# A change to a kernel

A Trainium2 kernel in Tile. Each change is traced through the code before it is run; then its result is given, and at the end why.

## The inputs

The reference program's inputs, by name, type and shape:

~~~text
L0_attn_x: float32 [16, 256, 128]
L0_attn_wq1: float32 [16, 128, 8]
L0_attn_wk1: float32 [16, 128, 8]
L0_attn_wq2: float32 [16, 128, 8]
L0_attn_wk2: float32 [16, 128, 8]
L0_attn_wv: float32 [16, 128, 8]
L0_attn_ln_gamma: float32 [128]
L0_attn_ln_beta: float32 [128]
L0_attn_lamb: float32 []
L0_ffn_gate_w: float32 [128, 8]
L0_ffn_gate_b: float32 [8]
L0_ffn_sw1: float32 [1, 128, 256]
L0_ffn_sb1: float32 [1, 256]
L0_ffn_sw2: float32 [1, 128, 128]
L0_ffn_sb2: float32 [1, 128]
L0_ffn_rw1: float32 [8, 128, 256]
L0_ffn_rb1: float32 [8, 256]
L0_ffn_rw2: float32 [8, 128, 128]
L0_ffn_rb2: float32 [8, 128]
L1_attn_Wq: float32 [128, 128]
L1_attn_Wk: float32 [128, 128]
L1_attn_Wv: float32 [128, 128]
L1_attn_Wo: float32 [128, 128]
L1_ffn_Wg: float32 [128, 8]
L1_ffn_bg: float32 [8]
L1_ffn_W1: float32 [8, 128, 512]
L1_ffn_b1: float32 [8, 512]
L1_ffn_W2: float32 [8, 256, 128]
L1_ffn_b2: float32 [8, 128]
~~~

## The kernel

This version passes the check below. Parts that the changes do not touch are left out, as marked.

~~~python
from contextlib import ExitStack
import concourse.bass as bass
import concourse.tile as tile
from concourse import mybir
from concourse.masks import make_identity
# ... lines 6 to 11 stand in the diff
PSUM = bass.MemoryType.PSUM
P = 128
EPS = 1e-5
MASKED = -1e30
@with_exitstack
def kernel_body(ctx: ExitStack, tc: tile.TileContext, a: dict, out: bass.AP):
    nc = tc.nc
    x_in = a["L0_attn_x"]
    B, T, C = x_in.shape
    H, _, D = a["L0_attn_wq1"].shape
    E = a["L0_ffn_gate_w"].shape[1]
    TB = 512
    NCH = TB // P
    BPB = TB // T
    NBLK = B * T // TB
    NT = T // P
    G = H // 4
    F0 = a["L0_ffn_rw2"].shape[1]
    F1 = a["L1_ffn_W2"].shape[1]
# ... lines 31 to 44 stand in the diff
        return psb.tile([P, 2, 512], FP, tag="big", name=name)
    def small(name):
        return pss.tile([P, 512], FP, tag="small", name=name)
    x_flat = x_in.flatten_outer_dims().rearrange("(n c p) d -> n p c d", c=NCH, p=P)
    out_flat = out.flatten_outer_dims().rearrange("(n c p) d -> n p c d", c=NCH, p=P)
    xs = []
    for n in range(NBLK):
        xt = xp.tile([P, NCH, C], FP, name=f"x{n}")
        nc.sync.dma_start(out=xt, in_=x_flat[n])
        xs.append(xt)
    ident = const.tile([P, P], FP, name="ident")
    make_identity(nc, ident)
    def bcast_row(src, n, name):
# ... lines 58 to 104 stand in the diff
        mv = lnp.tile([P, NCH, 2], FP, tag="mv", name=f"mv_{key}")
        for c in range(nchunk):
            nc.vector.bn_stats(st[:, c, :], src[:, c, :])
            nc.vector.bn_aggr(mv[:, c, :], st[:, c, :])
        rstd = lnp.tile([P, NCH], FP, tag="rstd", name=f"rstd_{key}")
        nc.vector.tensor_scalar(rstd[:, :nchunk], mv[:, :nchunk, 1], EPS, None, ALU.add)
        nc.gpsimd.tensor_tensor(rstd[:, :nchunk], rstd[:, :nchunk], mhalf[:, :nchunk], ALU.pow)
        for c in range(nchunk):
# ... lines 113 to 270 stand in the diff
            self.causal = layer == 1
            self.W = 2 if layer == 0 else 1
            if self.causal:
                self.by_s = [(0, 0, T), (T, P, P)]
                self.by_t = [(0, 0, P), (P, 0, T)]
                self.cols = 3 * P
            else:
# ... lines 278 to 284 stand in the diff
                for g in range(G):
                    group = {"key": f"{seq['key']}_{g}"}
                    for w in range(self.W):
                        u = {"key": f"{group['key']}_{w}", "g": g, "w": w}
                        args = (seq, group, u)
                        yield [self.maxima(*args), self.weights(*args), self.sums(*args)]
        def begin_sequence(self, seq):
            wv = wv_0 if self.layer == 0 else wv_1
            seq["x"] = self.xnT[:, seq["bb"] * T : (seq["bb"] + 1) * T]
            va = vaug[turn["v"] % NV]
            turn["v"] += 1
            pv = small(f"pv_{seq['key']}")
            for c in range(NT):
                nc.tensor.matmul(
                    pv[:, c * P : (c + 1) * P], lhsT=seq["x"][:, c * P : (c + 1) * P], rhs=wv,
                    start=True, stop=True,
                )
            nc.vector.tensor_copy(
                va[:, :, :, 0:D], pv[:, : NT * P].rearrange("p (c h d) -> p c h d", h=H, d=D)
            )
            seq["v"] = va
            seq["o"] = atp.tile([P, self.W, NT, H, D + 1], FP, tag="oall", name=f"oall_{seq['key']}")
        def begin_group(self, seq, group, g):
            wq, wk = (wq_0, wk_0) if self.layer == 0 else (wq_1, wk_1)
            q = atp.tile([P, self.W, T], FP, tag="q", bufs=3, name=f"q_{group['key']}")
            k = atp.tile([P, self.W, T], FP, tag="k", bufs=3, name=f"k_{group['key']}")
            for w in range(self.W):
                pq = small(f"pq_{group['key']}_{w}")
                nc.tensor.matmul(pq[:, 0:T], lhsT=wq[:, w, g, :], rhs=seq["x"], start=True, stop=True)
                nc.tensor.matmul(pq[:, T : 2 * T], lhsT=wk[:, w, g, :], rhs=seq["x"], start=True, stop=True)
                nc.scalar.copy(q[:, w, :], pq[:, 0:T])
                nc.scalar.activation(k[:, w, :], pq[:, T : 2 * T], AF.Identity, bias=k_ones)
            group["q"], group["k"] = q, k
        def scores(self, name, jp, stationary, moving, w, blocks, mask):
            sc = big(name)
# ... lines 320 to 324 left out
            for c, (col, first, size) in enumerate(blocks):
                for jj in range(2):
                    s = slice(32 * (2 * jp + jj), 32 * (2 * jp + jj) + 32)
                    nc.tensor.matmul(
                        sc[:, jj, col : col + size],
                        lhsT=stationary[s, w, c * P : (c + 1) * P],
                        rhs=moving[s, w, first : first + size],
# ... lines 332 to 334 left out
        def maxima(self, seq, group, u):
            if u["g"] == 0 and u["w"] == 0:
                self.begin_sequence(seq)
# ... lines 338 to 342 left out
            for jp in range(2):
# ... lines 344 to 346 left out
                if self.causal:
                    for c, (col, first, size) in enumerate(self.by_t):
                        nc.vector.tensor_reduce(
                            mp[:, c, 2 * jp : 2 * jp + 2, D : D + 1],
                            sc[:, :, col : col + size], AX.X, ALU.max, negate=True,
                        )
                else:
                    nc.vector.tensor_reduce(
                        mp[:, :, 2 * jp : 2 * jp + 2, D].rearrange("p c j -> p j c"),
                        sc.rearrange("p j (c s) -> p j c s", s=T), AX.X, ALU.max, negate=True,
                    )
                yield
        def weights(self, seq, group, u):
            q, k, w = group["q"], group["k"], u["w"]
            pm = small(f"pm_{u['key']}")
            for c in range(NT):
                nc.tensor.transpose(
                    pm[:, c * P : (c + 1) * P], u["m"][:, c].rearrange("p j s -> p (j s)"), ident
                )
            nc.vector.tensor_tensor(q[:, w, :], pm[:, :T], q[:, w, :], ALU.add)
            yield
            ex = atp.tile([P, 4, self.cols], FP, tag="ex", name=f"ex_{u['key']}")
            u["ex"] = ex
            for jp in range(2):
                sc = self.scores(f"ss_{u['key']}_{jp}", jp, k, q, w, self.by_s, masks["st"])
                nc.scalar.activation(
                    ex[:, 2 * jp : 2 * jp + 2, :], sc[:, :, : self.cols], AF.Exp, scale=ATT_SCALE
                )
                yield
        def sums(self, seq, group, u):
            g, w, W = u["g"], u["w"], self.W
            if w == 0:
                group["av"] = small(f"av_{group['key']}")
            av = group["av"]
            for c, (col, first, size) in enumerate(self.by_s):
                for j in range(4):
                    nc.tensor.matmul(
                        av[32 * j : 32 * j + 32, w * T + first : w * T + first + size],
                        lhsT=seq["v"][:, c, 4 * g + j, :],
                        rhs=u["ex"][:, j, col : col + size],
                        start=(c == 0), stop=(c == NT - 1),
                    )
            yield
# ... lines 390 to 392 left out
            nc.scalar.copy(avs, av[:, : W * T])
            yield
            po = small(f"po_{group['key']}")
            for i in range(W * NT):
                nc.tensor.transpose(po[:, i * P : (i + 1) * P], avs[:, i * P : (i + 1) * P], ident)
            nc.vector.tensor_copy(
                seq["o"][:, :, :, 4 * g : 4 * g + 4, :].rearrange("p w c j d -> p (w c) j d"),
                po[:, : W * T].rearrange("p (i j s) -> p i j s", j=4, s=32)[:, :, :, 0 : D + 1],
            )
            yield
            if g == G - 1:
# ... lines 404 to 409 stand in the diff
            rden = atp.tile([P, N, 1], FP, tag="rden", name=f"rden_{key}")
            nc.vector.reciprocal(rden, flat[:, :, D : D + 1])
            if self.layer == 0:
                nc.vector.tensor_scalar(rden[:, N // 2 :], rden[:, N // 2 :], lamb, None, ALU.mult)
            pr = atp.tile([P, N, D], FP, tag="pr", name=f"pr_{key}")
            nc.vector.tensor_tensor(pr, flat[:, :, 0:D], rden.to_broadcast([P, N, D]), ALU.mult)
            if self.layer == 0:
                o = atp.tile([P, NT, C], FP, tag="o", name=f"o_{key}")
                nc.gpsimd.tensor_tensor(
                    o.rearrange("p c d -> p (c d)"),
                    pr[:, : N // 2].rearrange("p n d -> p (n d)"),
                    pr[:, N // 2 :].rearrange("p n d -> p (n d)"), ALU.subtract,
                )
                normalized(o, NT, o, key)
                nc.gpsimd.tensor_tensor(o, o, gamma.unsqueeze(1).to_broadcast([P, NT, C]), ALU.mult)
                nc.gpsimd.tensor_tensor(o, o, beta.unsqueeze(1).to_broadcast([P, NT, C]), ALU.add)
                nc.gpsimd.tensor_tensor(xtok, xtok, o, ALU.add)
            else:
                prc = pr.rearrange("p (c h) d -> p c (h d)", c=NT)
                pt = small(f"pt_{key}")
                for c in range(NT):
                    nc.tensor.transpose(pt[:, c * P : (c + 1) * P], prc[:, c, :], ident)
                oT = atp.tile([P, T], FP, tag="oT", name=f"aoT_{key}")
                nc.scalar.copy(oT, pt[:, :T])
                py = small(f"py_{key}")
                for c in range(NT):
                    nc.tensor.matmul(
                        py[:, c * P : (c + 1) * P], lhsT=oT[:, c * P : (c + 1) * P], rhs=wo_1,
                        start=True, stop=True,
                    )
                nc.vector.tensor_tensor(
# ... lines 441 to 453 stand in the diff
        for i, raw in enumerate(srcs):
            nc.gpsimd.tensor_copy(t[:, i, :, :, 0:D], raw.rearrange("c (g j d) -> c g j d", j=4, d=D))
        return t.rearrange("c i g j s -> c i g (j s)")
    def raw_heads(name):
        return load(a[name].rearrange("h c d -> c h d"), [P, H, D], name).rearrange("c h d -> c (h d)")
    wq_0 = strips([raw_heads("L0_attn_wq1"), raw_heads("L0_attn_wq2")], "wq_0")
    wk_0 = strips([raw_heads("L0_attn_wk1"), raw_heads("L0_attn_wk2")], "wk_0")
    wv_0 = raw_heads("L0_attn_wv")
    gamma = bcast_row(a["L0_attn_ln_gamma"], C, "gamma")
    beta = bcast_row(a["L0_attn_ln_beta"], C, "beta")
    lamb = const.tile([P, 1], FP, name="lamb")
    nc.scalar.dma_start(out=lamb, in_=a["L0_attn_lamb"].partition_broadcast(P))
    keep = const.tile([P, 1], FP, name="keep")
# ... lines 467 to 481 stand in the diff
    wo_1 = load(a["L1_attn_Wo"], [P, C], "Wo")
    ones_row = const.tile([P, 4, 32], FP, name="ones_row")
    nc.gpsimd.memset(ones_row, 0.0)
    nc.gpsimd.memset(ones_row[:, :, D : D + 1], 1.0)
    one1 = const.tile([P, P], FP, name="one1")
    nc.gpsimd.memset(one1, 1.0)
    k_ones = const.tile([P, 1], FP, name="k_ones")
    ps = small("k_ones_ps")
    nc.tensor.matmul(
        ps[:, 0:1], lhsT=ones_row[0:1].rearrange("p j s -> p (j s)"), rhs=one1[0:1, 0:1],
        start=True, stop=True,
    )
    nc.vector.tensor_copy(k_ones, ps[:, 0:1])
    ident_bf = const.tile([P, P], BF, name="ident_bf")
    nc.vector.tensor_copy(ident_bf, ident)
    masks = {}
    for name, row, col in (("ts", 1, -1), ("st", -1, 1)):
        m32 = const.tile([P, 3, P], FP, tag="m32", name=f"m32_{name}")
        nc.gpsimd.memset(m32, 0.0)
        for blk in (0, 2):
            nc.gpsimd.affine_select(
                out=m32[:, blk, :], in_=m32[:, blk, :], pattern=[[col, P]], compare_op=ALU.is_ge,
                fill=MASKED, base=0, channel_multiplier=row,
            )
        m = const.tile([P, 3 * P], BF, name=f"mask_{name}")
        nc.vector.tensor_copy(m, m32.rearrange("p b t -> p (b t)"))
        masks[name] = m
    NV, NM = 2, 3
    vaug, mpad = [], []
    for i in range(NV):
        t = const.tile([P, NT, H, 32], FP, name=f"vaug{i}")
        nc.gpsimd.memset(t, 0.0)
        nc.gpsimd.memset(t[:, :, :, D : D + 1], 1.0)
        vaug.append(t)
    for i in range(NM):
# ... lines 517 to 523 stand in the diff
        if unit is not None:
            under_way.append(unit)
            stages.append(unit.pop(0))
        parts = [s for s in reversed(stages) if s is not None]
# ... lines 528 to 540 stand in the diff
    "L0_ffn_sw1", "L0_ffn_sb1", "L0_ffn_sw2", "L0_ffn_sb2", "L0_ffn_rw1", "L0_ffn_rb1",
    "L0_ffn_rw2", "L0_ffn_rb2", "L1_attn_Wq", "L1_attn_Wk", "L1_attn_Wv", "L1_attn_Wo",
    "L1_ffn_Wg", "L1_ffn_bg", "L1_ffn_W1", "L1_ffn_b1", "L1_ffn_W2", "L1_ffn_b2",
]
def kernel(**inputs):
    import numpy as _np
    import concourse.bacc as _bacc
    import concourse.tile as _tile
    from concourse import mybir as _mybir
# ... lines 550 to 552 left out
    for name in _INS:
        arr = _np.ascontiguousarray(inputs[name])
        arrays[f"in_{name}_dram"] = arr
        args[name] = nc.dram_tensor(
            f"in_{name}_dram", arr.shape, _mybir.dt.from_np(arr.dtype), kind="ExternalInput"
        ).ap()
    shape = inputs["L0_attn_x"].shape
    out = nc.dram_tensor("out_0_dram", shape, _mybir.dt.from_np(_np.dtype("float32")), kind="ExternalOutput").ap()
# ... lines 561 to 564 left out
~~~

## The check

Each version is built for the chip and then run in the instruction-level simulator with its race detector on. The run must end, and the outputs must be finite and agree with the reference within bounds. A version can fail by a data race, a semaphore race, a deadlock, NaN or inf, wrong values, a read of memory that it has not written, or a refusal by the build. The simulator fills memory that was never written with NaN and refuses most reads of bytes that still belong to an earlier tile. Tile gives a tile its slot at its first write; tiles of one tag take their slots in the order in which the code first writes them, while other ready work may be reordered; a deadlock over slots is found when the kernel is built.

## Change 1, to the kernel above

~~~diff
--- before.py
+++ after.py
@@ -6,6 +6,7 @@
 from concourse._compat import with_exitstack
 FP = mybir.dt.float32
 BF = mybir.dt.bfloat16
+I32 = mybir.dt.int32
 AF = mybir.ActivationFunctionType
 ALU = mybir.AluOpType
 AX = mybir.AxisListType
@@ -31,14 +32,21 @@
     K1 = F1 // P
     ATT_SCALE = float(D) ** -0.5
     assert C == P and H * D == P and F0 == P and T == 2 * P and 2 * T == TB
+    HB = NBLK // 2
+    HCH = HB * NCH
+    TS = 2 * P
+    NTILE = 2 * HB * TB // TS + E - 1
+    NSLOT = NTILE * TS
+    BIG = 1 << 14
+    assert NSLOT < BIG
     const = ctx.enter_context(tc.tile_pool(name="const", bufs=1))
     wp = ctx.enter_context(tc.tile_pool(name="weights", bufs=1))
     xp = ctx.enter_context(tc.tile_pool(name="x", bufs=1))
     lnp = ctx.enter_context(tc.tile_pool(name="ln", bufs=2))
-    gatep = ctx.enter_context(tc.tile_pool(name="gate", bufs=2))
+    gatep = ctx.enter_context(tc.tile_pool(name="gate", bufs=1))
     ffp = ctx.enter_context(tc.tile_pool(name="ffn", bufs=3))
     atp = ctx.enter_context(tc.tile_pool(name="attn", bufs=2))
-    dram = ctx.enter_context(tc.tile_pool(name="dram", bufs=2, space=bass.MemoryType.DRAM))
+    dram = ctx.enter_context(tc.tile_pool(name="dram", bufs=1, space=bass.MemoryType.DRAM))
     psb = ctx.enter_context(tc.tile_pool(name="psb", bufs=2, space=PSUM))
     pss = ctx.enter_context(tc.tile_pool(name="pss", bufs=4, space=PSUM))
     def big(name):
@@ -58,47 +66,105 @@
         t = const.tile([P, n], FP, name=name)
         nc.scalar.dma_start(out=t, in_=src.partition_broadcast(P))
         return t
-    gate_w0 = wp.tile([P, E], FP, name="gate_w0")
-    nc.scalar.dma_start(out=gate_w0, in_=a["L0_ffn_gate_w"])
-    gate_b0 = bcast_row(a["L0_ffn_gate_b"], E, "gate_b0")
     def load(src, shape, name):
         t = wp.tile(shape, FP, name=name)
         nc.scalar.dma_start(out=t, in_=src)
         return t
-    w1_0 = [load(a["L0_ffn_sw1"][0], [P, 2 * F0], "sw1")]
-    w2_0 = [load(a["L0_ffn_sw2"][0], [P, C], "sw2")]
-    for e in range(E):
-        w1_0.append(load(a["L0_ffn_rw1"][e], [P, 2 * F0], f"rw1_{e}"))
-        w2_0.append(load(a["L0_ffn_rw2"][e], [P, C], f"rw2_{e}"))
-    b2_0 = wp.tile([E + 1, C], FP, name="b2_0")
-    nc.scalar.dma_start(out=b2_0[0:E, :], in_=a["L0_ffn_rb2"])
-    nc.scalar.dma_start(out=b2_0[E : E + 1, :], in_=a["L0_ffn_sb2"])
-    def hidden_bias(parts, name):
-        rows = sum(p.shape[0] for p in parts)
+    gate_w = [load(a["L0_ffn_gate_w"], [P, E], "gate_w0"), load(a["L1_ffn_Wg"], [P, E], "gate_w1")]
+    gate_b = [bcast_row(a["L0_ffn_gate_b"], E, "gate_b0"), bcast_row(a["L1_ffn_bg"], E, "gate_b1")]
+    sw1 = load(a["L0_ffn_sw1"][0], [P, 2 * F0], "sw1")
+    sw2 = load(a["L0_ffn_sw2"][0], [P, C], "sw2")
+    def hidden_bias(src, rows, name):
         raw = wp.tile([rows, P], FP, name=name + "_raw")
-        r = 0
-        for p in parts:
-            nc.scalar.dma_start(out=raw[r : r + p.shape[0], :], in_=p)
-            r += p.shape[0]
+        nc.scalar.dma_start(out=raw, in_=src)
         ps = small(name + "_ps")
         nc.tensor.transpose(ps[:, :rows], raw, ident[:rows, :rows])
         t = wp.tile([P, rows], FP, name=name)
         nc.vector.tensor_copy(t, ps[:, :rows])
         return t
-    b1_0 = hidden_bias(
-        [
-            a["L0_ffn_sb1"].rearrange("e (k f) -> (e k) f", f=P),
-            a["L0_ffn_rb1"].rearrange("e (k f) -> (e k) f", f=P),
-        ],
-        "b1_0",
-    )
+    sb1 = hidden_bias(a["L0_ffn_sb1"].rearrange("e (k f) -> (e k) f", f=P), 2, "sb1")
+    sb2 = bcast_row(a["L0_ffn_sb2"][0], C, "sb2")
+    nc.vector.tensor_scalar(sb2, sb2, 0.5, None, ALU.mult)
+    W1C = [2 * F0, 2 * F1]
+    KF = [1, K1]
+    WC = [2 * F0 + C + C + 2, 2 * F1 + K1 * C + C + 2 * K1]
+    wcat = []
+    srcs = [
+        (a["L0_ffn_rw1"], a["L0_ffn_rw2"], a["L0_ffn_rb2"], a["L0_ffn_rb1"]),
+        (a["L1_ffn_W1"], a["L1_ffn_W2"], a["L1_ffn_b2"], a["L1_ffn_b1"]),
+    ]
+    def gather_weights(layer):
+        w1, w2, b2, b1 = srcs[layer]
+        wc = dram.tile([E * P, WC[layer]], FP, name=f"wcat{layer}")
+        col = W1C[layer]
+        nc.scalar.dma_start(out=wc[:, 0:col], in_=w1.rearrange("e p f -> (e p) f"))
+        v = wc.rearrange("(e p) f -> e p f", p=P)
+        for k in range(KF[layer]):
+            nc.scalar.dma_start(out=v[:, :, col : col + C], in_=w2[:, k * P : (k + 1) * P, :])
+            col += C
+        nc.scalar.dma_start(
+            out=v[:, :, col : col + C], in_=b2.unsqueeze(1).to_broadcast([E, P, C])
+        )
+        col += C
+        nk = 2 * KF[layer]
+        b1t = hidden_bias(b1.rearrange("e (k f) -> (e k) f", f=P), E * nk, f"b1_{layer}")
+        nc.scalar.dma_start(
+            out=wc[:, col : col + nk].rearrange("(e p) k -> p e k", p=P),
+            in_=b1t.rearrange("p (e k) -> p e k", k=nk),
+        )
+        wcat.append(wc)
+    gather_weights(0)
+    zero = const.tile([P, 1, C], FP, name="zero")
+    nc.gpsimd.memset(zero, 0.0)
+    slots_x, slots_y = [], []
+    for h in range(2):
+        sx = dram.tile([NSLOT, C], FP, name=f"slots_x{h}")
+        nc.scalar.dma_start(
+            out=sx.rearrange("(p i) d -> p i d", p=P),
+            in_=zero.to_broadcast([P, NSLOT // P, C]),
+        )
+        slots_x.append(sx)
+        slots_y.append(dram.tile([NSLOT, C], FP, name=f"slots_y{h}"))
     mhalf = const.tile([P, NCH], FP, name="mhalf")
     nc.gpsimd.memset(mhalf, -0.5)
+    ones = const.tile([P, P], FP, name="ones")
+    nc.gpsimd.memset(ones, 1.0)
     earlier = const.tile([P, E, E], FP, name="earlier")
     nc.gpsimd.memset(earlier, 1.0)
     nc.gpsimd.affine_select(
         out=earlier, in_=earlier, pattern=[[1, E], [-1, E]], compare_op=ALU.is_gt,
         fill=0.0, base=0, channel_multiplier=0,
+    )
+    before = const.tile([P, P], FP, name="before")
+    nc.gpsimd.memset(before, 1.0)
+    nc.gpsimd.affine_select(
+        out=before, in_=before, pattern=[[1, P]], compare_op=ALU.is_gt,
+        fill=0.0, base=0, channel_multiplier=-1,
+    )
+    same = const.tile([P, E], FP, name="same")
+    nc.vector.tensor_reduce(
+        same, ident.rearrange("p (c e) -> p e c", e=E), AX.X, ALU.add
+    )
+    sums_ce = const.tile([P, HCH * E + E], FP, name="sums_ce")
+    nc.vector.tensor_copy(
+        sums_ce[:, : HCH * E].rearrange("p (c e) -> p c e", e=E),
+        same.unsqueeze(1).to_broadcast([P, HCH, E]),
+    )
+    nc.vector.tensor_copy(sums_ce[:, HCH * E :], same)
+    nc.gpsimd.affine_select(
+        out=sums_ce[:, : HCH * E], in_=sums_ce[:, : HCH * E], pattern=[[E, HCH], [0, E]],
+        compare_op=ALU.is_gt, fill=0.0, base=0, channel_multiplier=-1,
+    )
+    NK = HB * TB // TS
+    full = const.tile([P, E, NK], FP, name="full")
+    nc.gpsimd.iota(
+        full, pattern=[[0, E], [TS, NK]], base=0, channel_multiplier=0,
+        allow_small_or_imprecise_dtypes=True,
+    )
+    number = const.tile([P, NTILE, E], FP, name="number")
+    nc.gpsimd.iota(
+        number, pattern=[[1, NTILE], [0, E]], base=0, channel_multiplier=0,
+        allow_small_or_imprecise_dtypes=True,
     )
     def normalized(src, nchunk, dst, key):
         st = lnp.tile([P, NCH, 6], FP, tag="st", name=f"st_{key}")
@@ -113,158 +179,297 @@
             nc.vector.tensor_scalar(
                 dst[:, c, :], src[:, c, :], mv[:, c, 0:1], rstd[:, c : c + 1], ALU.subtract, ALU.mult
             )
-    def normalized_T(n, key):
-        xn = lnp.tile([P, NCH, C], FP, tag="xn", name=f"xn_{key}")
+    def normalized_T(n, key, tag, bufs):
+        xn = lnp.tile([P, NCH, C], FP, tag="xn" + tag, bufs=bufs[0], name=f"xn_{key}")
         normalized(xs[n], NCH, xn, key)
         ps = small(f"xnT_ps_{key}")
         for c in range(NCH):
             nc.tensor.transpose(ps[:, c * P : (c + 1) * P], xn[:, c, :], ident)
-        xnT = lnp.tile([P, TB], FP, tag="xnT", bufs=3, name=f"xnT_{key}")
+        xnT = lnp.tile([P, TB], FP, tag="xnT" + tag, bufs=bufs[1], name=f"xnT_{key}")
         nc.scalar.copy(xnT, ps)
-        return xnT
-    def gates(xnT, gate_w, gate_b, layer, key):
-        rows = E + 1 if layer == 0 else E
-        ps = small(f"lg_ps_{key}")
-        for c in range(NCH):
-            nc.tensor.matmul(
-                ps[:, c * E : (c + 1) * E], lhsT=xnT[:, c * P : (c + 1) * P], rhs=gate_w,
-                start=True, stop=True,
-            )
-        lg = gatep.tile([P, NCH, E], FP, tag="lg", name=f"lg_{key}")
-        nc.vector.tensor_tensor(
-            lg, ps[:, : NCH * E].rearrange("p (c e) -> p c e", e=E),
-            gate_b.unsqueeze(1).to_broadcast([P, NCH, E]), ALU.add,
-        )
-        mx = gatep.tile([P, NCH, 1], FP, tag="mx", name=f"mx_{key}")
-        nc.vector.tensor_reduce(mx, lg, AX.X, ALU.max)
-        ex = gatep.tile([P, NCH, E], FP, tag="ex", name=f"ex_{key}")
-        nc.vector.tensor_tensor(ex, lg, mx.to_broadcast([P, NCH, E]), ALU.subtract)
-        nc.scalar.activation(ex, ex, AF.Exp)
-        sm = gatep.tile([P, NCH, 1], FP, tag="sm", name=f"sm_{key}")
-        nc.vector.tensor_reduce(sm, ex, AX.X, ALU.add)
-        nc.vector.reciprocal(sm, sm)
-        other = lg.unsqueeze(2).to_broadcast([P, NCH, E, E])
-        own = lg.unsqueeze(3).to_broadcast([P, NCH, E, E])
-        gt = gatep.tile([P, NCH, E, E], FP, tag="gt", name=f"gt_{key}")
-        eq = gatep.tile([P, NCH, E, E], FP, tag="eq", name=f"eq_{key}")
-        nc.vector.tensor_tensor(gt, other, own, ALU.is_gt)
-        nc.vector.tensor_tensor(eq, other, own, ALU.is_equal)
-        nc.gpsimd.tensor_tensor(
-            eq, eq, earlier.unsqueeze(1).to_broadcast([P, NCH, E, E]), ALU.mult
-        )
-        nc.vector.tensor_tensor(gt, gt, eq, ALU.add)
-        rank = gatep.tile([P, NCH, E], FP, tag="rank", name=f"rank_{key}")
-        nc.vector.tensor_reduce(rank, gt, AX.X, ALU.add)
-        nc.vector.scalar_tensor_tensor(ex, rank, 1.5, ex, ALU.is_lt, ALU.mult)
-        cw = gatep.tile([P, NCH, E + 1], FP, tag="cw", name=f"cw_{key}")
-        nc.vector.tensor_tensor(cw[:, :, 0:E], ex, sm.to_broadcast([P, NCH, E]), ALU.mult)
-        if layer == 0:
-            nc.gpsimd.memset(cw[:, :, E : E + 1], 1.0)
-        else:
-            top = gatep.tile([P, NCH, 1], FP, tag="top", name=f"top_{key}")
-            nc.vector.tensor_reduce(top, cw[:, :, 0:E], AX.X, ALU.add)
-            nc.vector.tensor_scalar(top, top, 1e-6, None, ALU.add)
-            nc.vector.reciprocal(top, top)
+        return xn, xnT
+    SYNC = mybir.DependencyInfo(mybir.DependencyClass.Sync, mybir.DependencyReason.DATA)
+    WAIT = object()
+    done_of = [0] * NBLK
+    class FFN:
+        def __init__(self, layer, which, h, last=False):
+            self.layer, self.h, self.last = layer, h, last
+            self.after = 3 * layer + 2 * which
+            self.computed = False
+            self.key = f"f{layer}{which}_{h}"
+            self.blocks = range(h * HB, (h + 1) * HB)
+            self.sx, self.sy = slots_x[h], slots_y[h]
+        def dispatch(self):
+            key, layer = self.key, self.layer
+            lg = gatep.tile([P, HCH, E], FP, tag="lg", bufs=3, name=f"lg_{key}")
+            self.xn, self.xnT = [], []
+            for i, n in enumerate(self.blocks):
+                while done_of[n] < self.after:
+                    yield WAIT
+                xn, xnT = normalized_T(n, f"{key}_{n}", "f", (6, 8))
+                self.xn.append(xn)
+                self.xnT.append(xnT)
+                yield
+                ps = small(f"lg_ps_{key}_{n}")
+                for c in range(NCH):
+                    nc.tensor.matmul(
+                        ps[:, c * E : (c + 1) * E], lhsT=xnT[:, c * P : (c + 1) * P],
+                        rhs=gate_w[layer], start=True, stop=True,
+                    )
+                nc.vector.tensor_tensor(
+                    lg[:, i * NCH : (i + 1) * NCH, :],
+                    ps[:, : NCH * E].rearrange("p (c e) -> p c e", e=E),
+                    gate_b[layer].unsqueeze(1).to_broadcast([P, NCH, E]), ALU.add,
+                )
+                yield
+            while turn["routing"]:
+                yield WAIT
+            turn["routing"] = True
+            s3, s1 = [P, HCH, E], [P, HCH, 1]
+            def tmp(name, shape=s3, bufs=None):
+                return gatep.tile(shape, FP, tag=name, name=f"{name}_{key}", bufs=bufs)
+            s4 = [P, HCH, E, E]
+            other, own = lg.unsqueeze(2).to_broadcast(s4), lg.unsqueeze(3).to_broadcast(s4)
+            gt, eq = tmp("gt", s4, 1), tmp("eq", s4, 1)
+            nc.vector.tensor_tensor(eq, other, own, ALU.is_equal)
+            nc.gpsimd.tensor_tensor(eq, eq, earlier.unsqueeze(1).to_broadcast(s4), ALU.mult)
+            nc.vector.tensor_tensor(gt, other, own, ALU.is_gt)
+            yield
+            mx, ex = tmp("mx", s1), tmp("ex")
+            nc.vector.tensor_reduce(mx, lg, AX.X, ALU.max)
+            nc.vector.tensor_tensor(ex, lg, mx.to_broadcast(s3), ALU.subtract)
+            nc.scalar.activation(ex, ex, AF.Exp)
+            nc.vector.tensor_tensor(gt, gt, eq, ALU.add)
+            rank = tmp("rank")
+            nc.vector.tensor_reduce(rank, gt, AX.X, ALU.add)
+            taken = tmp("taken")
+            nc.vector.tensor_scalar(taken, rank, 1.5, None, ALU.is_lt)
+            yield
+            tk = taken.rearrange("p c e -> p (c e)")
+            ps = small(f"cnt_ps_{key}")
+            nc.tensor.matmul(ps[:, 0:1], lhsT=tk, rhs=ones[:, 0:1], start=True, stop=True)
+            cnt = tmp("cnt", [P, 1])
+            nc.vector.tensor_copy(cnt, ps[:, 0:1])
+            cntb = tmp("cntb", [P, P])
+            nc.vector.tensor_scalar(cntb, ones, cnt, None, ALU.mult)
+            yield
+            N = HCH * E
+            pos = small(f"pos_ps_{key}")
+            nc.tensor.matmul(pos[:, : N + E], lhsT=cntb, rhs=sums_ce, start=True, stop=False)
+            nc.tensor.matmul(pos[:, :N], lhsT=before, rhs=tk, start=False, stop=True)
+            total = tmp("total", [P, E, 1])
+            nc.vector.tensor_copy(total[:, :, 0], pos[:, N : N + E])
+            part = tmp("part", [P, E, NK])
+            nc.vector.tensor_tensor(part, total.to_broadcast([P, E, NK]), full, ALU.is_gt)
+            tiles = tmp("tiles", [P, E])
+            nc.vector.tensor_reduce(tiles, part, AX.X, ALU.add)
+            yield
+            part2 = tmp("part2", [P, E, E])
             nc.vector.tensor_tensor(
-                cw[:, :, 0:E], cw[:, :, 0:E], top.to_broadcast([P, NCH, E]), ALU.mult
-            )
-        psT = small(f"cwT_ps_{key}")
-        for c in range(NCH):
-            nc.tensor.transpose(psT[:rows, c * P : (c + 1) * P], cw[:, c, 0:rows], ident)
-        cwT = gatep.tile([E + 1, TB], FP, tag="cwT", bufs=3, name=f"cwT_{key}")
-        nc.scalar.copy(cwT[:rows], psT[:rows])
-        kept = dram.tile([E + 1, TB], FP, tag="cw", bufs=3, name=f"cwD_{key}")
-        nc.sync.dma_start(out=kept[:rows], in_=cwT[:rows])
-        return cwT, kept
-    def finish_ffn(n, acc, key):
-        oT = ffp.tile([P, TB], FP, tag="oT", bufs=2, name=f"oT_{key}")
-        nc.scalar.copy(oT, acc)
-        ps = small(f"o_ps_{key}")
-        for c in range(NCH):
-            nc.tensor.transpose(ps[:, c * P : (c + 1) * P], oT[:, c * P : (c + 1) * P], ident)
-        nc.vector.scalar_tensor_tensor(
-            xs[n].rearrange("p c d -> p (c d)"), ps, 0.5, xs[n].rearrange("p c d -> p (c d)"),
-            ALU.mult, ALU.add,
-        )
-    def glu(hidden, lhs_act, lhs_lin, xnT, func, bias_act, bias_lin, key):
-        nc.tensor.matmul(hidden[:, 0, :], lhsT=lhs_act, rhs=xnT, start=True, stop=True)
-        nc.tensor.matmul(hidden[:, 1, :], lhsT=lhs_lin, rhs=xnT, start=True, stop=True)
-        s = ffp.tile([P, TB], FP, tag="s", name=f"s_{key}")
-        nc.scalar.activation(s, hidden[:, 0, :], func, bias=bias_act)
-        h = ffp.tile([P, TB], FP, tag="h", name=f"h_{key}")
-        nc.vector.scalar_tensor_tensor(h, hidden[:, 1, :], bias_lin, s, ALU.add, ALU.mult)
-        return h
-    AHEAD = 3
-    class FFN:
-        def __init__(self, layer, which, n, last=False):
-            self.layer, self.n, self.last = layer, n, last
-            self.key = f"f{layer}{which}_{n}"
-        def prepare(self):
-            gate_w, gate_b = (gate_w0, gate_b0) if self.layer == 0 else (gate_w1, gate_b1)
-            self.rows = E + 1 if self.layer == 0 else E
-            self.xnT = normalized_T(self.n, self.key)
-            self.cwT, self.cwD = gates(self.xnT, gate_w, gate_b, self.layer, self.key)
-            self.spread = {}
-            for e in range(AHEAD):
-                self.load_spread(e)
-        def load_spread(self, e):
-            if e < E:
-                cwb = ffp.tile([P, TB], FP, tag="cwb", bufs=2 * AHEAD + 2, name=f"cwb_{self.key}_{e}")
-                nc.sync.dma_start(out=cwb, in_=self.cwD[e : e + 1, :].to_broadcast([P, TB]))
-                self.spread[e] = cwb
+                part2, earlier, tiles.unsqueeze(1).to_broadcast([P, E, E]), ALU.mult
+            )
+            first = tmp("first", [P, E])
+            nc.vector.tensor_reduce(first, part2, AX.X, ALU.add)
+            end = tmp("end", [P, E])
+            nc.vector.tensor_tensor(end, first, tiles, ALU.add)
+            nc.vector.tensor_scalar(first, first, float(TS), None, ALU.mult)
+            slot = tmp("slot")
+            nc.vector.tensor_tensor(
+                slot, pos[:, :N].rearrange("p (c e) -> p c e", e=E),
+                first.unsqueeze(1).to_broadcast(s3), ALU.add,
+            )
+            yield
+            low, high = tmp("low"), tmp("high")
+            nc.vector.scalar_tensor_tensor(low, slot, -float(BIG), taken, ALU.add, ALU.mult)
+            nc.vector.tensor_tensor(high, slot, taken, ALU.mult)
+            at = tmp("at", [P, 2, HCH])
+            nc.vector.tensor_reduce(at[:, 0, :], low, AX.X, ALU.min)
+            nc.vector.tensor_reduce(at[:, 1, :], high, AX.X, ALU.max)
+            nc.vector.tensor_tensor(
+                low, low, at[:, 0, :].unsqueeze(2).to_broadcast(s3), ALU.is_equal
+            )
+            nc.vector.tensor_tensor(
+                high, high, at[:, 1, :].unsqueeze(2).to_broadcast(s3), ALU.is_equal
+            )
+            nc.vector.tensor_scalar(at[:, 0, :], at[:, 0, :], float(BIG), None, ALU.add)
+            idx = gatep.tile([P, 2, HCH], I32, tag="idx", bufs=3, name=f"idx_{key}")
+            nc.vector.tensor_copy(idx, at)
+            self.idx = idx
+            yield
+            over = tmp("over", [P, NTILE, E])
+            nc.vector.tensor_tensor(
+                over, number, end.unsqueeze(1).to_broadcast([P, NTILE, E]), ALU.is_ge
+            )
+            expert = tmp("expert", [P, NTILE])
+            nc.vector.tensor_reduce(expert, over, AX.X, ALU.add)
+            nc.vector.tensor_scalar(expert, expert, float(E - 1), float(P), ALU.min, ALU.mult)
+            rows = gatep.tile([P, NTILE], I32, tag="rows", bufs=3, name=f"rows_{key}")
+            nc.vector.tensor_copy(rows, expert)
+            self.rows = rows
+            yield
+            sm = tmp("sm", s1)
+            nc.vector.tensor_reduce(sm, ex, AX.X, ALU.add)
+            nc.vector.reciprocal(sm, sm)
+            nc.vector.tensor_tensor(ex, ex, sm.to_broadcast(s3), ALU.mult)
+            wgt = tmp("wgt", [P, 2, HCH], 3)
+            nc.vector.tensor_tensor(low, low, ex, ALU.mult)
+            nc.vector.tensor_tensor(high, high, ex, ALU.mult)
+            nc.vector.tensor_reduce(wgt[:, 0, :], low, AX.X, ALU.add)
+            nc.vector.tensor_reduce(wgt[:, 1, :], high, AX.X, ALU.add)
+            if layer == 1:
+                top = tmp("top", [P, HCH])
+                nc.vector.tensor_tensor(top, wgt[:, 0, :], wgt[:, 1, :], ALU.add)
+                nc.vector.tensor_scalar(top, top, 1e-6, None, ALU.add)
+                nc.vector.reciprocal(top, top)
+                nc.vector.tensor_tensor(
+                    wgt, wgt, top.unsqueeze(1).to_broadcast([P, 2, HCH]), ALU.mult
+                )
+            nc.vector.tensor_scalar(wgt, wgt, 0.5, None, ALU.mult)
+            self.wgt = wgt
+            turn["routing"] = False
+            yield
+            self.scattered = []
+            for c in range(HCH):
+                for j in range(2):
+                    s = nc.gpsimd.indirect_dma_start(
+                        out=self.sx[:, :],
+                        out_offset=bass.IndirectOffsetOnAxis(ap=idx[:, j, c : c + 1], axis=0),
+                        in_=self.xn[c // NCH][:, c % NCH, :], in_offset=None,
+                    )
+                    for t in self.scattered:
+                        tc.declare_no_dep(s.ins, t.ins, reason="no slot twice")
+                    self.scattered.append(s)
+                yield
         def units(self):
             if self.layer == 0:
-                us = [(None, 0)] + [(e, 0) for e in range(E)]
-            else:
-                us = [(e, f) for e in range(E) for f in range(K1)]
-            for i, (e, f) in enumerate(us):
-                made = {}
-                yield [
-                    self.hidden(e, f, made),
-                    None,
-                    self.output(e, f, made, first=(i == 0), last=(i == len(us) - 1)),
-                ]
-        def hidden(self, e, f, made):
-            k = f"{self.key}_{e}_{f}"
-            if e is not None and f == 0:
-                self.load_spread(e + AHEAD)
-            if self.layer == 0:
-                i = 0 if e is None else e + 1
-                act, lin = slice(0, F0), slice(F0, 2 * F0)
-                w1, b1, row, func = w1_0[i], b1_0, 2 * i, AF.Silu
-                b_act, b_lin = row, row + 1
-            else:
-                act = slice((K1 + f) * P, (K1 + f + 1) * P)
-                lin = slice(f * P, (f + 1) * P)
-                w1, b1, row, func = w1_1[e], b1_1, 2 * K1 * e, AF.Gelu
-                b_act, b_lin = row + K1 + f, row + f
-            h = glu(
-                big(f"hid_{k}"), w1[:, act], w1[:, lin], self.xnT, func,
-                b1[:, b_act : b_act + 1], b1[:, b_lin : b_lin + 1], k,
-            )
-            if e is not None:
-                hw = ffp.tile([P, TB], FP, tag="hw", name=f"hw_{k}")
-                nc.gpsimd.tensor_tensor(hw, h, self.spread[e], ALU.mult)
-                h = hw
+                for i in range(HB):
+                    made = {}
+                    yield [self.shared_hidden(i, made), None, self.shared_output(i, made)]
+            self.loaded = {}
+            for j in range(NTILE):
+                u = {"j": j, "key": f"{self.key}_{j}"}
+                yield [self.begin(u), self.hidden(u), None, self.output(u)]
+        def shared_hidden(self, i, made):
+            k = f"{self.key}_s{i}"
+            hid = big(f"hid_{k}")
+            for z in range(2):
+                nc.tensor.matmul(
+                    hid[:, z, :], lhsT=sw1[:, z * F0 : (z + 1) * F0], rhs=self.xnT[i],
+                    start=True, stop=True,
+                )
+            s = ffp.tile([P, TB], FP, tag="s", name=f"s_{k}")
+            nc.scalar.activation(s, hid[:, 0, :], AF.Silu, bias=sb1[:, 0:1])
+            h = ffp.tile([P, TB], FP, tag="h", name=f"h_{k}")
+            nc.vector.scalar_tensor_tensor(h, hid[:, 1, :], sb1[:, 1:2], s, ALU.add, ALU.mult)
             made["h"] = h
             yield
-        def output(self, e, f, made, first, last):
-            if first:
-                self.acc = small(f"acc_{self.key}")
-                b2 = b2_0 if self.layer == 0 else b2_1
+        def shared_output(self, i, made):
+            ps = small(f"so_{self.key}_{i}")
+            for c in range(NCH):
                 nc.tensor.matmul(
-                    self.acc, lhsT=b2[: self.rows], rhs=self.cwT[: self.rows], start=True, stop=False
-                )
-            if self.layer == 0:
-                w2 = w2_0[0 if e is None else e + 1]
-            else:
-                w2 = w2_1[e][:, f, :]
-            nc.tensor.matmul(self.acc, lhsT=w2, rhs=made["h"], start=False, stop=last)
-            if last:
-                finish_ffn(self.n, self.acc, self.key)
+                    ps[:, c * P : (c + 1) * P], lhsT=made["h"][:, c * P : (c + 1) * P], rhs=sw2,
+                    start=True, stop=True,
+                )
+            x = xs[self.blocks[i]]
+            nc.gpsimd.tensor_tensor(x, x, sb2.unsqueeze(1).to_broadcast([P, NCH, C]), ALU.add)
+            nc.vector.scalar_tensor_tensor(
+                x.rearrange("p c d -> p (c d)"), ps, 0.5, x.rearrange("p c d -> p (c d)"),
+                ALU.mult, ALU.add,
+            )
+            yield
+        def load_tile(self, j):
+            layer, k = self.layer, f"{self.key}_{j}"
+            wt = ffp.tile([P, WC[layer]], FP, tag="wt", bufs=4, name=f"wt_{k}")
+            row = nc.sync.value_load(self.rows[0:1, j : j + 1], min_val=0, max_val=(E - 1) * P)
+            nc.sync.dma_start(out=wt, in_=wcat[layer][bass.ds(row, P), :])
+            xg = ffp.tile([P, 2, C], FP, tag="xg", bufs=4, name=f"xg_{k}")
+            ld = nc.sync.dma_start(
+                out=xg, in_=self.sx[j * TS : (j + 1) * TS, :].rearrange("(p i) d -> p i d", i=2)
+            )
+            for s in self.scattered:
+                tc.add_manual_dep(ld.ins, s.ins.name, SYNC, reason="every row may be here")
+            self.loaded[j] = wt, xg
+        def begin(self, u):
+            j = u["j"]
+            for t in range(4) if j == 0 else [j + 3]:
+                if t < NTILE:
+                    self.load_tile(t)
+            u["wt"], xg = self.loaded.pop(j)
+            ps = small(f"xT_ps_{u['key']}")
+            for i in range(2):
+                nc.tensor.transpose(ps[:, i * P : (i + 1) * P], xg[:, i, :], ident)
+            u["xT"] = ffp.tile([P, TS], FP, tag="xT", name=f"xT_{u['key']}")
+            nc.scalar.copy(u["xT"], ps[:, :TS])
+            yield
+        def hidden(self, u):
+            layer, wt, xT = self.layer, u["wt"], u["xT"]
+            K = KF[layer]
+            bias = W1C[layer] + K * C + C
+            hid = big(f"hid_{u['key']}")
+            act0, lin0, func = (0, 1, AF.Silu) if layer == 0 else (K, 0, AF.Gelu)
+            for z, base in ((0, act0), (1, lin0)):
+                for k in range(K):
+                    nc.tensor.matmul(
+                        hid[:, z, k * TS : (k + 1) * TS],
+                        lhsT=wt[:, (base + k) * P : (base + k + 1) * P], rhs=xT,
+                        start=True, stop=True,
+                    )
+            s = ffp.tile([P, K, TS], FP, tag="s", name=f"s_{u['key']}")
+            h = ffp.tile([P, K, TS], FP, tag="h", name=f"h_{u['key']}")
+            for k in range(K):
+                nc.scalar.activation(
+                    s[:, k, :], hid[:, 0, k * TS : (k + 1) * TS], func,
+                    bias=wt[:, bias + act0 + k : bias + act0 + k + 1],
+                )
+            for k in range(K):
+                nc.vector.scalar_tensor_tensor(
+                    h[:, k, :], hid[:, 1, k * TS : (k + 1) * TS],
+                    wt[:, bias + lin0 + k : bias + lin0 + k + 1], s[:, k, :], ALU.add, ALU.mult,
+                )
+            u["h"] = h
+            yield
+        def output(self, u):
+            layer, wt, j = self.layer, u["wt"], u["j"]
+            K, w2 = KF[layer], W1C[layer]
+            ps = small(f"y_ps_{u['key']}")
+            for i in range(2):
+                for k in range(K):
+                    nc.tensor.matmul(
+                        ps[:, i * P : (i + 1) * P], lhsT=u["h"][:, k, i * P : (i + 1) * P],
+                        rhs=wt[:, w2 + k * C : w2 + (k + 1) * C], start=(k == 0), stop=(k == K - 1),
+                    )
+            y = ffp.tile([P, 2, C], FP, tag="y", name=f"y_{u['key']}")
+            b2 = wt[:, w2 + K * C : w2 + (K + 1) * C].unsqueeze(1).to_broadcast([P, 2, C])
+            nc.vector.tensor_tensor(
+                y, ps[:, :TS].rearrange("p (i d) -> p i d", i=2), b2, ALU.add
+            )
+            nc.scalar.dma_start(
+                out=self.sy[j * TS : (j + 1) * TS, :].rearrange("(p i) d -> p i d", i=2), in_=y
+            )
+            self.computed = j == NTILE - 1
+            yield
+        def combine(self):
+            while not self.computed:
+                yield WAIT
+            for i, n in enumerate(self.blocks):
+                for c in range(NCH):
+                    t = i * NCH + c
+                    for j in range(2):
+                        g = ffp.tile([P, C], FP, tag="g", bufs=8, name=f"g_{self.key}_{t}_{j}")
+                        nc.gpsimd.indirect_dma_start(
+                            out=g[:, :], out_offset=None, in_=self.sy[:, :],
+                            in_offset=bass.IndirectOffsetOnAxis(
+                                ap=self.idx[:, j, t : t + 1], axis=0
+                            ),
+                        )
+                        nc.vector.scalar_tensor_tensor(
+                            xs[n][:, c, :], g, self.wgt[:, j, t : t + 1], xs[n][:, c, :],
+                            ALU.mult, ALU.add,
+                        )
+                    yield
+                done_of[n] = self.after + 1
                 if self.last:
-                    nc.sync.dma_start(out=out_flat[self.n], in_=xs[self.n])
-            yield
+                    nc.sync.dma_start(out=out_flat[n], in_=xs[n])
     class Attention:
         def __init__(self, layer, n):
             self.layer, self.n, self.key = layer, n, f"a{layer}_{n}"
@@ -278,7 +483,10 @@
                 self.by_s = self.by_t = [(0, 0, T), (T, 0, T)]
                 self.cols = 2 * T
         def prepare(self):
-            self.xnT = normalized_T(self.n, self.key)
+            while done_of[self.n] < 3 * self.layer + 1 or turn["a"] < self.layer * NBLK + self.n:
+                yield WAIT
+            _, self.xnT = normalized_T(self.n, self.key, "a", (2, 3))
+            yield
         def units(self):
             for bb in range(BPB):
                 seq = {"bb": bb, "key": f"{self.key}_{bb}"}
@@ -404,6 +612,8 @@
                 self.end_sequence(seq)
         def end_sequence(self, seq):
             key = seq["key"]
+            if seq["bb"] == BPB - 1:
+                done_of[self.n] = 3 * self.layer + 2
             xtok = xs[self.n][:, seq["bb"] * NT : (seq["bb"] + 1) * NT, :]
             N = self.W * NT * H
             flat = seq["o"].rearrange("p w c h d -> p (w c h) d")
@@ -441,13 +651,6 @@
                     xtok.rearrange("p c d -> p (c d)"), py[:, :T],
                     xtok.rearrange("p c d -> p (c d)"), ALU.add,
                 )
-    items = [FFN(0, 0, n) for n in range(NBLK)]
-    items += [Attention(0, n) for n in range(NBLK)]
-    items += [FFN(0, 1, n) for n in range(NBLK)]
-    items += [FFN(1, 0, n) for n in range(NBLK)]
-    items += [Attention(1, n) for n in range(NBLK)]
-    items += [FFN(1, 1, n, last=True) for n in range(NBLK)]
-    items[0].prepare()
     def strips(srcs, name):
         t = wp.tile([P, len(srcs), G, 4, 32], FP, name=name)
         nc.gpsimd.memset(t, 0.0)
@@ -467,15 +670,7 @@
     nc.vector.tensor_scalar(keep, lamb, -1.0, 1.0, ALU.mult, ALU.add)
     nc.vector.tensor_scalar(gamma, gamma, keep, None, ALU.mult)
     nc.vector.tensor_scalar(beta, beta, keep, None, ALU.mult)
-    gate_w1 = load(a["L1_ffn_Wg"], [P, E], "gate_w1")
-    gate_b1 = bcast_row(a["L1_ffn_bg"], E, "gate_b1")
-    w1_1 = [load(a["L1_ffn_W1"][e], [P, 2 * F1], f"W1_{e}") for e in range(E)]
-    w2_1 = [
-        load(a["L1_ffn_W2"][e].rearrange("(k f) d -> f k d", f=P), [P, K1, C], f"W2_{e}")
-        for e in range(E)
-    ]
-    b2_1 = load(a["L1_ffn_b2"], [E, C], "b2_1")
-    b1_1 = hidden_bias([a["L1_ffn_b1"].rearrange("e (k f) -> (e k) f", f=P)], "b1_1")
+    gather_weights(1)
     wq_1 = strips([load(a["L1_attn_Wq"], [P, C], "Wq")], "wq_1")
     wk_1 = strips([load(a["L1_attn_Wk"], [P, C], "Wk")], "wk_1")
     wv_1 = load(a["L1_attn_Wv"], [P, C], "Wv")
@@ -517,7 +712,7 @@
         t = const.tile([P, NT, 4, 32], FP, name=f"mpad{i}")
         nc.gpsimd.memset(t, 0.0)
         mpad.append(t)
-    turn = {"v": 0, "m": 0}
+    turn = {"v": 0, "m": 0, "a": 0, "routing": False}
     under_way = []
     def step(unit=None):
         stages = [u.pop(0) for u in under_way]
@@ -528,13 +723,93 @@
         while parts:
             parts = [s for s in parts if next(s, "done") != "done"]
         under_way[:] = [u for u in under_way if u]
-    for i, item in enumerate(items):
-        for j, unit in enumerate(item.units()):
+    between = []
+    def advance(n, only=None):
+        went = 0
+        for name, gen in list(between):
+            if only is not None and name != only:
+                continue
+            while went < n:
+                said = next(gen, "done")
+                if said is WAIT:
+                    break
+                if said == "done":
+                    between[:] = [b for b in between if b[0] != name]
+                    break
+                went += 1
+        return went
+    def finish(name):
+        while any(b[0] == name for b in between):
+            if advance(1, name) == 0 and any(b[0] == name for b in between):
+                if under_way:
+                    step()
+                else:
+                    assert advance(1), name
+    ffn, attn = {}, {}
+    for layer in range(2):
+        for h in range(2):
+            for which in range(2):
+                ffn[layer, which, h] = FFN(layer, which, h, last=(layer == 1 and which == 1))
+            attn[layer, h] = [Attention(layer, n) for n in range(h * HB, (h + 1) * HB)]
+    def route(layer, which, h):
+        between.append((f"D{layer}{which}{h}", ffn[layer, which, h].dispatch()))
+    def collect(layer, which, h):
+        between.append((f"K{layer}{which}{h}", ffn[layer, which, h].combine()))
+    def norms(layer, h):
+        for i, it in enumerate(attn[layer, h]):
+            between.append((f"N{layer}{h}{i}", it.prepare()))
+    def compute(layer, which, h, rate):
+        finish(f"D{layer}{which}{h}")
+        for unit in ffn[layer, which, h].units():
             step(unit)
-            if j == 2 and i + 1 < len(items):
-                items[i + 1].prepare()
+            advance(rate)
+    heads = {}
+    def attend(layer, h, first, last, rate):
+        for i in range(first, last):
+            finish(f"N{layer}{h}{i}")
+            turn["a"] += 1
+            for unit in attn[layer, h][i].units():
+                step(unit)
+                advance(rate)
+    route(0, 0, 0)
+    route(0, 0, 1)
+    collect(0, 0, 0)
+    norms(0, 0)
+    collect(0, 0, 1)
+    norms(0, 1)
+    route(0, 1, 0)
+    collect(0, 1, 0)
+    route(1, 0, 0)
+    route(0, 1, 1)
+    collect(1, 0, 0)
+    norms(1, 0)
+    collect(0, 1, 1)
+    route(1, 0, 1)
+    collect(1, 0, 1)
+    norms(1, 1)
+    route(1, 1, 0)
+    route(1, 1, 1)
+    collect(1, 1, 0)
+    collect(1, 1, 1)
+    compute(0, 0, 0, 3)
+    compute(0, 0, 1, 3)
+    attend(0, 0, 0, 4, 1)
+    attend(0, 1, 0, 2, 2)
+    compute(0, 1, 0, 2)
+    attend(0, 1, 2, 4, 2)
+    compute(1, 0, 0, 2)
+    compute(0, 1, 1, 2)
+    attend(1, 0, 0, 3, 3)
+    compute(1, 0, 1, 2)
+    attend(1, 0, 3, 4, 3)
+    attend(1, 1, 0, 4, 2)
+    compute(1, 1, 0, 3)
+    compute(1, 1, 1, 3)
     while under_way:
         step()
+        advance(2)
+    while between:
+        assert advance(1) or not between
 _INS = [
     "L0_attn_x", "L0_attn_wq1", "L0_attn_wk1", "L0_attn_wq2", "L0_attn_wk2", "L0_attn_wv",
     "L0_attn_ln_gamma", "L0_attn_ln_beta", "L0_attn_lamb", "L0_ffn_gate_w", "L0_ffn_gate_b",
~~~

### Trace

1. Hunks in order.
- Header: adds I32, HB, HCH, TS, NTILE, NSLOT, BIG; gatep and dram go to bufs=1.
- Weights: per-expert SBUF weights become DRAM rows `wcat0/1`; adds DRAM `slots_x/slots_y` per half, and constants `before`, `same`, `sums_ce`, `full`, `number`.
- `normalized_T`: separate tags "xnf"/"xnTf" (6, 8) and "xna"/"xnTa" (2, 3).
- FFN: top-2 dispatch by indirect scatter, 23 expert tiles, combine by gather; `declare_no_dep` and `add_manual_dep` appear.
- Attention: `prepare` waits on `done_of`; `end_sequence` sets it.
- Driver: generators in `between`, with `advance`, `finish`, `compute`, `attend`.

2. Sizes. `attend(0, 0, 0, 4, 1)` gives HB=4, so NBLK=8 and HCH=16. `cnt` has P rows from `lhsT=tk` with HCH*E columns, so E=8. T=256 and BPB=2. NTILE = 2*4*512/256 + 7 = 23, NSLOT = 5888 = 128*46, below BIG = 16384. `K * TS` must fit 512 columns of `hid`, and with K1=2 it does. NK=8.

3. Does 23 tiles suffice? There are 4096 assignments, each expert rounded up to 256: at most floor((4096 + 8*255)/256) = 23. `part` counts k with total > 256k, which is the ceiling, and 2048 tokens per expert at most need NK=8. Closed.

4. Slot arithmetic. `same[p,e]` is 1 where p%8==e. The select on `sums_ce` keeps 8c - p > 0, so p = 8c'+e survives exactly for c' < c. `before[k,m]` keeps m > k. The first matmul writes 136 columns with start=True, the second adds on 128 with start=False: the bits were set by the first, so it accumulates, as the Trainium skill's PSUM page states. Columns 128 to 135 keep the totals. `total` reads the same tile after both by bank-level dependency. Correct.

5. Selecting two slots. `low` = (slot-BIG)*taken is negative only when taken, so its min is the smaller slot; `high` max is the larger one, above 0 because two distinct slots exist. Ranks with `earlier` as tie-break give exactly two below 1.5. All values are integers below 2^24, hence exact. Weights are ex/sum, halved, and in layer 1 divided by top+1e-6: the removed formula.

6. Expert of a tile: `number >= end` counted over e, `min` 7, times 128. For j past the last end it is 7, so row 896 + 128 = 1024 rows, in bounds of `wcat`. Column layout: layer 0 is 256+128+128+2 = 514, layer 1 is 512+256+128+4 = 900. In `hidden`, layer 1 has act0=2 and lin0=0, the old `(K1 + f)` and `f`; layer 0 has 0 and 1. Bias base is W1C+K*C+C, which matches the write order in `gather_weights`.

7. Unwritten memory? `slots_x` is filled with zeros over (p i) = 5888 rows before the scatters. Later FFNs find stale but finite rows in padding. `slots_y` is written by all 23 tiles through "(p i) d" before a gather is traced, since `combine` waits on `self.computed`. Slot row 2p+i goes to column i*128+p and back by the same map. `turn`, `sb2`, `idx` and `wgt` all exist before a generator reads them.

8. Trace order. done values: K00 gives 1, attention 2, K01 3, K10 4, attention 5; `after` is 0, 2, 3, 5, and `prepare` wants 1 or 4. They agree. `end_sequence` sets `done_of` before its own writes, but no yield stands between in the printed part, so no reader is traced in the middle. The shared output writes xs only after `dispatch` read it, because `finish(D…)` precedes `units`. The N generators require turn a >= 8*layer+n, and `attend` reaches exactly that when it calls `finish`.

9. Slots of "xnf", 6 buffers. D000 runs ahead of D001 in list order; D001's third tile waits on D000's scatters, already traced. Danger: D011 holds blocks 4, 5 during compute(0,1,0), then D100 wants four. K010 stands before D100, takes all of `went` for its 16 yields, then D100 takes its four in a row: 2+4 = 6. D100 goes on to its scatters before D011 asks for block 6, since it stands earlier and meets no WAIT. No cycle. D101 with D110: K011 and D101 stand earlier and consume the rate until D101 is done; D110 follows. "xnTf": 8 for D000+D001, later 4+2 at most before releases. Closed.

10. Single-buffered gate tags: `turn["routing"]` lets one dispatch in, and no WAIT lies inside that span. `lg`, `idx`, `rows`, `wgt` have 3; at most two routed FFNs await combine at a time, plus one starting.

11. "wt", 4 buffers. Begin(0) loads 0 to 3, begin(1) loads 4, which needs output(0), traced at step 3. Does output(0) need something behind wt4? SP order is wt3, xg3, wt4, xg4; xT_ps_3 needs xg3 only, and y_ps_0 is written before xT_ps_4. At compute(1,1,0) to (1,1,1), begin(0') needs one slot for wt0', freed by tile 19's output of the previous step; wt1' waits output(20), traced before xT_ps_1'. No cycle. In "small", `pos` and `av` can be held over steps, leaving two of four, and both end without needing a third held tile.

12. Scatter ordering. The `declare_no_dep` removes edges only among the 32 scatters of one FFN, whose rows are distinct by step 4. Does a tile load see all of them? `tc.add_manual_dep(ld.ins, s.ins.name, SYNC, ...)` names each. The Trainium skill's DMA page says that only the completion semaphore orders dependent DMAs, and this Sync edge supplies it.

13. Could scatter 2 lose its edge to earlier readers or to the zero fill, if the history keeps scatter 1 alone? For reuse of `slots_x0`, scatter data comes from xn, from xs, from gathers of whole `slots_y0`, from all 23 outputs, from all xg loads: ordered through data. For the first use against the zero fill there is no such chain; it holds if the history keeps the fill, or if scatter 2 stays behind scatter 1 on the Pool queue. The printed lines do not settle this; a risk, not a finding.

14. Repeated indices: within one scatter each partition has its own slot, so the DMA page's duplicate warning does not bite. The casting rule is not met: all are FP.

15. Engine rules: GpSimd operands are SBUF only (`eq`, `x`, `sb2`); PSUM is read by VectorE and ScalarE, one PSUM input each. PSUM is 2*2 + 4 = 8 banks. SBUF loses the resident expert weights and gains about 14.4 KB for wt, and 28 KB in xnf and xnTf: small.

16. Weighing: no step found a certain fault. The riskiest new access is the unordered scatter set into `slots_x`, closed by distinct slots and the manual Sync edges; the zero fill against the first scatters stays the residual race. A pass is forecast.

Verdict before the run: it passes the check (chance of passing: 73 in 100).

### Result

The version passed the check. It also gave the right result on a Trainium2 chip.

## Why change 1 passed

A near version deadlocked:

~~~text
DeadlockException: Deadlock detected!
Tile lg_f10_0_1128 (needed by I-9599, InstTensorTensor from kernel.py::219) is waiting for a slot of tag 'lg' of pool 'gate' (bufs=1); all of that tag's slots are held by lg_f01_1_1129.
Tile pq_a0_6_1_3_0_9835 (needed by I-9836, InstMatmult from kernel.py::517) is waiting for a slot of tag 'small' of pool 'pss' (bufs=4); all of that tag's slots are held by lg_ps_f10_0_0_9594, lg_ps_f10_0_1_9670, lg_ps_f10_0_2_9751, lg_ps_f10_0_3_9827.
If the tiles on a line above must be live at the same time, raise bufs= for their tag or give some of them another tag.
  line 832, in kernel: with _tile.TileContext(nc) as tc:
~~~

From that version to this one:

~~~diff
--- before.py
+++ after.py
@@ -202,5 +202,5 @@
         def dispatch(self):
             key, layer = self.key, self.layer
-            lg = gatep.tile([P, HCH, E], FP, tag="lg", name=f"lg_{key}")
+            lg = gatep.tile([P, HCH, E], FP, tag="lg", bufs=3, name=f"lg_{key}")
             self.xn, self.xnT = [], []
             for i, n in enumerate(self.blocks):
@@ -223,4 +223,7 @@
                 )
                 yield
+            while turn["routing"]:
+                yield WAIT
+            turn["routing"] = True
             s3, s1 = [P, HCH, E], [P, HCH, 1]
             def tmp(name, shape=s3, bufs=None):
@@ -324,4 +327,5 @@
             nc.vector.tensor_scalar(wgt, wgt, 0.5, None, ALU.mult)
             self.wgt = wgt
+            turn["routing"] = False
             yield
             self.scattered = []
@@ -709,5 +713,5 @@
         nc.gpsimd.memset(t, 0.0)
         mpad.append(t)
-    turn = {"v": 0, "m": 0, "a": 0}
+    turn = {"v": 0, "m": 0, "a": 0, "routing": False}
     under_way = []
     def step(unit=None):
~~~

The schedule most easily breaks where two `dispatch` generators overlap. `D100` stands before `D011` in `between`, but its `while done_of[n] < self.after` waits for `K010`. Meanwhile `D011` writes `lg` for blocks 4 and 5, then waits for attention on block 6. A slot goes with the first write, so `lg_f01_1_1129` takes it although `lg_f10_0_1128` was declared earlier.

With one `lg` slot, `lg_f10_0` cannot be written until `lg_f01_1` has its last read. That read is traced after blocks 6 and 7. The four `lg_ps_f10_0` tiles fill all four slots of `small`, since their adds write the blocked `lg`. `pq_a0_6_1_3` of block 6 then gets no slot, and block 6 is what `D011` needs. The message names both links, and the rule comes from it and from Tile's first-write slots.

`tag="lg", bufs=3` gives both tiles a slot and breaks the cycle. Most other gate tags, such as `ex` and `taken`, have one slot each; `idx`, `rows` and `wgt` have 3. `turn["routing"]` keeps a second dispatch from writing the single-slot tags before the first has traced its last reads. `bufs=3` without the flag is not run, so this pair does not show whether the flag is needed; the message names only `lg` and `small`.

The trace in hindsight. The forecast was right. Step 10 decided the point that the near version failed on: it names the flag, the absence of a `WAIT` inside the routing span, and 3 buffers for `lg`. Its reason, "at most two routed FFNs await combine at a time", suits `idx`, `rows` and `wgt`; it does not trace the half-filled `lg` of `D011` held before routing. Step 9 walks that overlap, 2+4 = 6, but only for "xnf" and "xnTf". Step 16 ranks the scatters as riskiest and leaves `lg` out. Step 13 rested on unseen behaviour of the builder; the pass settles its zero-fill doubt for the simulator's race detector, and the chip run only shows a right result.

To carry over. When generators that wait on each other's progress share a Tile tag, follow each tile from first write to last read across the waits, half-filled tiles included, and see whether a blocked one also pins PSUM slots that the awaited work needs.
